# A change to a kernel

A Trainium2 kernel in raw Bass. Each change is traced through the code before it is run; then its result is given, and at the end why.

## The inputs

From the reference program:

~~~python
kernel_name = 'mk_prb_d2_jaxref_r8_1ff470'
~~~

The reference program's inputs, by name, type and shape:

~~~text
L0_attn_x: float32 [32, 256, 128]
L0_attn_Wq: float32 [128, 128]
L0_attn_bq: float32 [128]
L0_attn_Wk: float32 [128, 128]
L0_attn_bk: float32 [128]
L0_attn_Wv: float32 [128, 128]
L0_attn_bv: float32 [128]
L0_attn_Wo: float32 [128, 128]
L0_attn_bo: float32 [128]
L0_attn_g: float32 [16]
L0_attn_Wg1: float32 [64, 128]
L0_attn_bg1: float32 [64]
L0_attn_Wg2: float32 [16, 64]
L0_attn_bg2: float32 [16]
L0_ffn_Wr1: float32 [128, 32]
L0_ffn_br1: float32 [32]
L0_ffn_Wr2: float32 [32, 8]
L0_ffn_br2: float32 [8]
L0_ffn_Ws1: float32 [128, 512]
L0_ffn_bs1: float32 [512]
L0_ffn_Ws2: float32 [512, 128]
L0_ffn_bs2: float32 [128]
L0_ffn_We1: float32 [8, 128, 512]
L0_ffn_be1: float32 [8, 512]
L0_ffn_We2: float32 [8, 512, 128]
L0_ffn_be2: float32 [8, 128]
L1_attn_A_re: float32 [128, 64]
L1_attn_A_im: float32 [128, 64]
L1_attn_log_dt: float32 [128]
L1_attn_C_re: float32 [128, 64]
L1_attn_C_im: float32 [128, 64]
L1_attn_D: float32 [128]
L1_attn_W_out: float32 [128, 256]
L1_attn_b_out: float32 [256]
L1_attn_gamma: float32 [128]
L1_attn_beta: float32 [128]
L1_ffn_attn_nw: float32 [128]
L1_ffn_attn_nb: float32 [128]
L1_ffn_wg: float32 [128, 8]
L1_ffn_inter_w: float32 [8, 128, 512]
L1_ffn_inter_b: float32 [8, 512]
L1_ffn_output_w: float32 [8, 512, 128]
L1_ffn_output_b: float32 [8, 128]
L1_ffn_res_inter_w: float32 [128, 512]
L1_ffn_res_inter_b: float32 [512]
L1_ffn_res_output_w: float32 [512, 128]
L1_ffn_res_output_b: float32 [128]
L1_ffn_res_coef: float32 [128, 2]
~~~

## The kernel

This version passes the check below. Parts that the changes do not touch are left out, as marked.

~~~python
from contextlib import ExitStack, contextmanager
import numpy as np
import concourse.bass as bass
from concourse import mybir
F32 = mybir.dt.float32
F16 = mybir.dt.float16
ALU = mybir.AluOpType
ACT = mybir.ActivationFunctionType
AX = mybir.AxisListType
P = 128
B, T, D = 32, 256, 128
TOKENS = B * T
TILES = TOKENS // P
H, DK = 16, 8
HG = 64
E = 8
EA = E + 1
INTER = 512
KI = INTER // P
# ... lines 20 to 22 left out
GROUP = 4
GROUPS = TILES // GROUP
GN = GROUP * P
# ... lines 26 to 28 left out
LOW = 16
CH = 8
LEAD = 3
KPAD = P + T
WCOLS = E + 2
LOT = 256
LOTS = (2 * TOKENS // LOT + E, TOKENS // LOT)
UNROLL = 4
BLANK = 8
BLANK_CHUNKS = [(i, k) for i in range(2) for k in range(LOTS[i] * LOT // (BLANK * P))]
P_DOWN = INTER
P_BIAS = P_DOWN + KI * D
P_OUT = P_BIAS + KI
PACK = P_OUT + D
ROW_ID, ROW_DW, ROW_W2, ROW_E1 = D, D + 1, D + 2, D + 3
ROW = D + 4
# ... lines 45 to 49 left out
C_ID, C_TRI, C_JREV, C_LAG, C_MASK = 0, 128, 256, 264, 296
# ... lines 51 to 56 left out
R_END = R_BO + D
class Chain:
    def __init__(self, engine, sem, first=0):
        self.engine, self.sem, self.first, self.n = engine, sem, first, 0
# ... lines 61 to 65 left out
    def link(self, instruction):
        self.did(instruction)
        self.settle()
@contextmanager
def stage(nc, prefix, names):
    sems = {n: nc.alloc_semaphore(prefix + n) for n in names}
    with nc.Block() as block:
        yield sems, block
    nc.clear_and_free_semaphores(list(sems.values()))
    nc.all_engine_barrier()
def wait_from(engine, sem, value):
    if isinstance(value, int) and value <= 0:
        return
    engine.wait_ge(sem, value)
def staggered(engine, steps, count=GROUPS, buffers=2):
# ... lines 81 to 93 left out
def build(nc, a, out):
    with ExitStack() as ctx:
        def sb(name, shape, dt=F32):
            return ctx.enter_context(nc.sbuf_tensor(name, shape, dt))
        ps = ctx.enter_context(nc.psum_tensor("ps", [P, 8, 512], F32))
        stream = sb("stream", [P, TILES, D])
        xT = sb("xT", [P, TOKENS])
        cst = sb("cst", [P, C_END])
        rows = sb("rows", [P, R_END])
# ... lines 103 to 109 left out
        slots = sb("slots", [P, 2, TILES], mybir.dt.int32)
        table = sb("table", [P, LOTS[0]])
        table_int = sb("table_int", [P, LOTS[0]], mybir.dt.int32)
        slot_dram = [nc.dram_tensor(f"slots{i}", [(LOTS[i] * LOT + i * TOKENS), ROW], F32).ap() for i in range(2)]
        y_dram = [nc.dram_tensor(f"y{i}", [3 * TOKENS + LOTS[i] * LOT, D], F32).ap() for i in range(2)]
        kernel_dram = nc.dram_tensor("conv_kernel", [P, KPAD], F32).ap()
        ident = cst[:, C_ID:C_ID + P]
        m = dict(ps=ps, stream=stream, xT=xT, cst=cst, rows=rows, ident=ident, ident16=ident16,
                 weights=weights, power=power, post=post, kernel_dram=kernel_dram, rowbuf=rowbuf,
                 slots=slots, table=table, table_int=table_int, slot_dram=slot_dram, y_dram=y_dram,
                 xn=rowbuf[:, :, 0:D], ratio=ratio, pack0=pack0)
        m["blank"] = sb("blank", [P, BLANK, ROW])
        m["zero"] = sb("zero", [P, P])
        for name in ("cleared", "blanked", "kernel_stored", "toeplitz0", "toeplitz1", "toeplitz2"):
            m[name] = ctx.enter_context(nc.semaphore(name))
        m["packs_loaded"] = ctx.enter_context(nc.semaphore("packs_loaded"))
# ... lines 126 to 132 stand in the diff
        attention(nc, a, m)
        grouped(nc, a, m, 0)
# ... lines 135 to 144 stand in the diff
    C1 = 6.28125
    C2 = float(np.float32(np.round((TWO_PI - C1) * 2 ** 20) / 2 ** 20))
    C3 = float(np.float32(TWO_PI - C1 - C2))
    L2 = 2 * LOW
    QUADS = L2 // 4
# ... lines 150 to 153 left out
    with ExitStack() as ctx:
        def sb(name, shape, dt=F32):
            return ctx.enter_context(nc.sbuf_tensor(name, shape, dt))
# ... lines 157 to 170 left out
        bias = sb("b_router", [HG + R1, 1])
# ... lines 172 to 175 left out
        zero, blank, xn = m["zero"], m["blank"], m["xn"]
        sem, block = ctx.enter_context(stage(nc, "k_",
            ("s4_loaded", "cst_loaded", "rows_loaded", "w_loaded", "dt", "args", "expo", "sine", "pair", "pick",
                "dcol", "turned_pair", "copied", "product", "product_out", "zeroed", "cleaned", "blank", "chain",
                "ones", "power", "moments", "rstd", "xn_ready", "turned", "xT_ready", "hidden_ready", "relu_ready",
                "gelu_done", "logits") + tuple(f"x{i}" for i in range(LOADS))))
        are, aim, cre, cim = (s4[:, NS * i:NS * (i + 1)] for i in range(4))
        log_dt, skip = s4[:, 4 * NS:4 * NS + 1], s4[:, 4 * NS + 1:4 * NS + 2]
        per_load = TILES // LOADS
        tiles = lambda g: slice(g * GROUP, g * GROUP + GROUP)
        columns = lambda g: slice(g * GN, g * GN + GN)
        def store_kernel(sp):
            sp.wait_ge(sem["product_out"], ROUNDS)
            for h in range(8):
                own = slice(LOW * h, LOW * h + LOW)
                sp.dma_start(m["kernel_dram"][h::8, 0:T].rearrange("g (i j) -> i g j", j=LOW),
                                 product[own, :, own]).then_inc(m["kernel_stored"], 16)
        @block.sync
        def _(sp):
            sp.dma_start(s4[:, :], a["s4"]).then_inc(sem["s4_loaded"], 16)
            for i in range(LOADS):
                some = slice(i * per_load, (i + 1) * per_load)
                sp.dma_start(stream[:, some, :], a["x"].rearrange("(t p) d -> p t d", p=P)[:, some, :])\
                  .then_inc(sem[f"x{i}"], 16)
            sp.wait_ge(sem["blank"], 1)
            rows = BLANK * P
            for i, k in BLANK_CHUNKS:
                if (i, k) == (1, 0):
# ... lines 204 to 212 stand in the diff
            pool.memset(m["power"][:, :], -0.5).then_inc(sem["power"], 1)
            pool.memset(blank[:, :, :], 0.0).then_inc(sem["cleaned"], 1)
            pool.wait_ge(sem["cleaned"], 1)
            pool.memset(blank[:, :, ROW_E1:ROW], -1.0)
            pool.iota(blank[:, :, ROW_ID], pattern=[[1, BLANK]], base=2 * TOKENS, channel_multiplier=BLANK,
                      allow_small_or_imprecise_dtypes=True).then_inc(sem["blank"], 1)
            pool.memset(pick[:, :, :, :], 0.0).then_inc(sem["pick"], 1)
            pool.memset(zero[:, :], 0.0).then_inc(sem["zeroed"], 1)
            pool.wait_ge(sem["zeroed"], 1)
# ... lines 222 to 233 left out
        def _(act):
# ... lines 235 to 238 left out
            act.dma_start(m["rows"][:, :], a["rows"]).then_inc(sem["rows_loaded"], 16)
# ... lines 240 to 260 left out
                act.wait_ge(sem["turned"], g + 1)
# ... lines 262 to 264 left out
                act.wait_ge(sem["hidden_ready"], g + 1)
# ... lines 266 to 368 left out
            def normalise(g):
                u = g % 2
                dve.wait_ge(sem["rstd"], g + 1)
                for k in range(GROUP):
                    ins = ts(xn[:, g * GROUP + k, :], stream[:, g * GROUP + k, :], mv[:, u, k, 0:1],
                             rstd[:, u, k:k + 1], ALU.subtract, ALU.mult)
                ins.then_inc(sem["xn_ready"], 1)
# ... lines 376 to 420 left out
                ins.then_inc(sem["turned"], 1)
# ... lines 422 to 427 left out
                  .then_inc(sem["hidden_ready"], 1)
# ... lines 429 to 469 left out
    ps, cst = m["ps"], m["cst"]
    logits = ps[:, 4, :].rearrange("p (t e) -> p t e", e=E)
    with ExitStack() as ctx:
        def sb(name, shape, dt=F32):
            return ctx.enter_context(nc.sbuf_tensor(name, shape, dt))
# ... lines 475 to 482 left out
        before = sb("before2", [P, E, TILES])
        lots = sb("lots", [P, 4, E])
        reached = sb("reached", [P, LOTS[0], E])
        sem, block = ctx.enter_context(stage(nc, "t_",
            ("loaded", "args", "expo", "gate", "gated", "mask", "counts", "chain")))
        jrev = cst[:, C_JREV:C_JREV + E].unsqueeze(1).broadcast_to([P, TILES, E])
        @block.sync
        def _(sp):
            sp.dma_start(wg2[:, :], a["wg2"]).then_inc(sem["loaded"], 16)
            sp.dma_start(gb[:, :], a["gate_bias"]).then_inc(sem["loaded"], 16)
        @block.tensor
        def _(pe):
            pe.wait_ge(sem["loaded"], 32)
            pe.matmul(ps[:, 0, 0:B], wg2[:, :], m["hsum"][:, :], start=True, stop=True).then_inc(sem["gate"], 1)
            count(pe, m, sem, chosen, ones, (1, 2))
        @block.scalar
        def _(act):
            act.wait_ge(sem["loaded"], 32)
            act.wait_ge(sem["gate"], 1)
            act.activation(m["gate"][:, :], ps[:, 0, 0:B], ACT.Sigmoid, bias=gb[:, 0:1], scale=1.0 / T)
            act.activation(gs[:, :], gb[:, 1:2], ACT.Sigmoid).then_inc(sem["gated"], 1)
            act.wait_ge(sem["args"], 1)
            act.activation(z[:, :, :], z[:, :, :], ACT.Exp).then_inc(sem["expo"], 1)
            act.wait_ge(sem["args"], 2)
            act.activation(v[2][:, :], v[2][:, :], ACT.Exp, scale=0.5).then_inc(sem["expo"], 1)
# ... lines 508 to 542 left out
                c.link(dve.tensor_copy(m["slots"][:, choice, :], v[4][:, :]))
# ... lines 544 to 549 left out
def attention(nc, a, m):
    ps, stream, xT, ident, ident16 = m["ps"], m["stream"], m["xT"], m["ident"], m["ident16"]
    QUADS = H // 4
    OUT0, IN, PV, OUT1 = 4, 5, 6, 7
    with ExitStack() as ctx:
        def sb(name, shape, dt=F32):
            return ctx.enter_context(nc.sbuf_tensor(name, shape, dt))
# ... lines 557 to 567 left out
        on = sb("on", [P, 2, D])
        onT = sb("onT", [P, T])
        sem, block = ctx.enter_context(stage(nc, "a_",
            ("loaded", "v_zero", "v_ready", "qk_projected", "qk_ready", "v_projected", "v_taken", "squared", "summed",
                "norms", "normal", "highs", "stacked", "q_turned", "k_turned", "q_taken", "k_taken", "scores",
                "probs", "pv", "oT_ready", "out_turned", "rsum", "on_ready", "on_turned", "onT_ready", "mixed", "added",
                "scattered")))
# ... lines 575 to 579 left out
        def _(sp):
            sp.dma_start(wqkv[:, :], a["wqkv"]).then_inc(sem["loaded"], 16)
            sp.dma_start(wo[:, :], a["wo"]).then_inc(sem["loaded"], 16)
            sp.dma_start(m["packs"][:, :, :], a["experts0"][:, 0:E, :]).then_inc(m["packs_loaded"], 16)
            sp.dma_start(m["pack0"][:, :], a["experts0"][:, E, :]).then_inc(m["pack0_loaded"], 16)
# ... lines 585 to 653 left out
                    pe.wait_ge(sem["added"], b)
# ... lines 655 to 703 left out
            pe.wait_ge(sem["loaded"], 32)
# ... lines 705 to 707 left out
        def _(act):
            def exponent(b, p):
# ... lines 710 to 712 left out
                act.activation(probs[:, p % 4, :, :, :].rearrange("p j k t -> p j (k t)"),
                               ps[:, 2 * (p % 2):2 * (p % 2) + 2, :], ACT.Exp,
                               scale=DK ** -0.5).then_inc(sem["probs"], 1)
# ... lines 716 to 728 left out
        @block.gpsimd
        def _(pool):
# ... lines 731 to 737 stand in the diff
                    scatter(b, n)
            pool.wait_ge(sem["scattered"], 16 * 2 * TILES)
        @block.vector
        def _(dve):
            rows = m["rows"]
            def take_out(b, half):
                dve.wait_ge(sem["pv"], b * QUADS + 2 * half + 2)
                if b:
                    dve.wait_ge(sem["out_turned"], b)
                dve.tensor_copy(oT[:, 2 * half:2 * half + 2, :], ps[:, PV, :].rearrange(
                    "p (g t) -> p g t", t=T)).then_inc(sem["oT_ready"], 1)
# ... lines 749 to 767 left out
                                  AX.X, ALU.add).then_inc(sem["summed"], 1)
            def roots(b):
                dve.wait_ge(sem["summed"], b + 1)
# ... lines 771 to 813 left out
            def gate(b):
                dve.wait_ge(sem["on_turned"], b + 1)
                dve.tensor_scalar(onT[:, :], ps[:, OUT0, 0:T], m["gate"][:, b:b + 1], None, ALU.mult)\
                   .then_inc(sem["onT_ready"], 1)
            def add(b):
                dve.wait_ge(sem["mixed"], b + 1)
                s = stream[:, 2 * b:2 * b + 2, :]
                dve.tensor_tensor(s, s, ps[:, OUT1, 0:T].rearrange("p (t d) -> p t d", d=D), ALU.add)\
                   .then_inc(sem["added"], 1)
# ... lines 823 to 857 left out
    pe.matmul(m["ps"][:, banks[1], :], ones[:, :], flat, start=True, stop=True).then_inc(sem["counts"], 1)
# ... lines 859 to 861 left out
        ins = dve.tensor_tensor_scan(before[:, e, :], ones[:, 0:TILES], totals[:, e, :], 0.0, ALU.mult, ALU.add)
# ... lines 863 to 868 left out
    where = m["slots"][:, choice, tile:tile + 1]
    return pool.indirect_dma_start(m["slot_dram"][layer], bass.IndirectOffsetOnAxis(ap=where, axis=0),
                                   m["rowbuf"][:, tile, :], None)
def grouped(nc, a, m, layer):
    ps, ident = m["ps"], m["ident"]
    lots = LOTS[layer]
    act_func = (ACT.Silu, ACT.Gelu_apprx_tanh)[layer]
    HALVES = LOT // P
    with ExitStack() as ctx:
        def sb(name, shape, dt=F32):
            return ctx.enter_context(nc.sbuf_tensor(f"{name}_{layer}", shape, dt))
        packs = m["packs"]
        own = sb("own", [P, UNROLL, PACK])
        nwb = sb("nwb_g", [P, 2])
        rows = sb("slot_rows", [P, UNROLL, HALVES, ROW])
        xs = sb("slot_x", [P, 2, LOT])
        hidden = sb("slot_h", [P, 2, KI, LOT])
        first = sb("first", [P, UNROLL, HALVES])
        weight = sb("weight", [P, UNROLL, HALVES])
        where = sb("where", [P, UNROLL, HALVES], mybir.dt.int32)
        y = sb("slot_y", [P, UNROLL, HALVES, D])
        sem, block = ctx.enter_context(stage(nc, f"r{layer}_",
            ["loaded", "own_ready", "turned", "x_ready", "upped", "hidden_ready", "downed",
                "first_ready", "picked", "weight_ready", "biased", "y_ready", "y_seen", "y_free"]
               + [f"rows{j}" for j in range(UNROLL)] + [f"sent{j}" for j in range(UNROLL)]))
        slots = m["slot_dram"][layer][0:lots * LOT, :].rearrange("(t p j) d -> p t (j d)", p=P, j=HALVES)
        @block.sync
        def _(sp):
            sp.dma_start(nwb[:, :], a["nwb"]).then_inc(sem["loaded"], 16)
            with sp.Fori(0, lots // UNROLL) as i:
                for j in range(UNROLL):
                    sp.wait_ge(sem["downed"], i * UNROLL + j + 1)
                    sp.wait_ge(sem["weight_ready"], i * UNROLL + j + 1)
                    sp.dma_start(rows[:, j, :, :].rearrange("p h d -> p (h d)"),
                                 slots[:, bass.ds(i * UNROLL + j, 1), :].rearrange("p t d -> p (t d)"))\
                      .then_inc(sem[f"rows{j}"], 16)
# ... lines 905 to 909 left out
                dve.wait_ge(sem["downed"], t + 1)
# ... lines 911 to 926 left out
                dve.wait_ge(sem["turned"], t + 1)
                dve.wait_ge(sem["upped"], (t + 1) * 2)
# ... lines 929 to 933 left out
                ins.then_inc(sem["x_ready"], 1)
            def put_y(t, j):
                dve.wait_ge(sem["weight_ready"], t + UNROLL + 1)
                dve.wait_ge(sem["downed"], t + UNROLL + 1)
                dve.tensor_tensor(y[:, j, :, :], ps[:, 6 + j % 2, 0:HALVES * D].rearrange("p (h d) -> p h d", d=D),
                                  own[:, j, P_OUT:PACK].unsqueeze(1).broadcast_to([P, HALVES, D]),
                                  ALU.add).then_inc(sem["biased"], 1)
                dve.wait_ge(sem["biased"], t + 1)
                for h in range(HALVES):
                    ins = dve.tensor_scalar(y[:, j, h, :], y[:, j, h, :], weight[:, j, h:h + 1], None, ALU.mult)
                ins.then_inc(sem["y_ready"], 1)
            dve.sem_inc(sem["x_ready"], 2)
            dve.sem_inc(sem["y_ready"], 2)
            dve.sem_inc(sem["weight_ready"], UNROLL)
            dve.wait_ge(sem["loaded"], 16)
# ... lines 949 to 954 left out
                pool.wait_ge(sem["y_ready"], t + 3)
# ... lines 956 to 967 left out
            pe.sem_inc(sem["downed"], UNROLL)
            pe.sem_inc(sem["upped"], 4)
            def turn(t, j):
                pe.wait_ge(sem[f"rows{j}"], rows_loaded(t, j))
                pe.wait_ge(sem["x_ready"], t + 1)
                for h in range(HALVES):
                    ins = pe.transpose(ps[:, 4 + j % 2, P * h:P * h + P], rows[:, j, h, 0:D], ident)
                ins.then_inc(sem["turned"], 1)
            def make_hidden(t, j):
                pe.wait_ge(sem["x_ready"], t + 3)
                pe.wait_ge(sem["own_ready"], t + 1)
                pe.wait_ge(sem["hidden_ready"], t + 1)
# ... lines 980 to 983 left out
                        ins.then_inc(sem["upped"], 1)
            def make_out(t, j):
                pe.wait_ge(sem["hidden_ready"], t + 3)
                pe.wait_ge(sem["y_ready"], t + 1)
                for h in range(HALVES):
                    for k in range(KI):
                        n = INTER + D * k
                        ins = pe.matmul(ps[:, 6 + j % 2, P * h:P * h + P], hidden[:, j % 2, k, P * h:P * h + P],
                                        own[:, j, n:n + D], start=(k == 0), stop=(k == KI - 1))
                ins.then_inc(sem["downed"], 1)
# ... lines 994 to 1007 left out
def shared0_and_gate1(nc, a, m):
    ps, stream, xT, ident, z = m["ps"], m["stream"], m["xT"], m["ident"], m["xn"]
    pack = m["pack0"]
    BUFFERS = 2
    EARLY = 12
    with ExitStack() as ctx:
        def sb(name, shape, dt=F32):
            return ctx.enter_context(nc.sbuf_tensor(name, shape, dt))
# ... lines 1016 to 1032 left out
        def _(sp):
            sp.dma_start(wg[:, :], a["wg"]).then_inc(sem["loaded"], 16)
            sp.dma_start(nwb[:, :], a["nwb"]).then_inc(sem["loaded"], 16)
            for g in range(GROUPS):
                if g >= BUFFERS:
                    sp.wait_ge(sem["consumed"], g - BUFFERS + 1)
                for c in range(2):
                    sp.dma_start(routed[:, g % BUFFERS, c, :, :], y[c][:, tiles(g), :])\
                      .then_inc(sem[f"routed{g % BUFFERS}"], 16)
            for q in range(LEAD):
                load_toeplitz(sp, m, q)
# ... lines 1044 to 1068 left out
            def make_out(g):
                pe.wait_ge(sem["hidden_ready"], (g + 1) * KI)
                if g:
                    pe.wait_ge(sem["summed"], g)
                for t in range(GROUP):
                    for k in range(KI):
                        n = P_DOWN + D * k
                        ins = pe.matmul(ps[:, 4, P * t:P * t + P], hidden[:, g % 2, k, P * t:P * t + P],
                                        pack[:, n:n + D], start=(k == 0), stop=(k == KI - 1))
                ins.then_inc(sem["downed"], 1)
# ... lines 1079 to 1140 left out
        def _(dve):
            c = Chain(dve, sem["chain"])
            tt, ts = dve.tensor_tensor, dve.tensor_scalar
            def add_routed(g):
                r = routed[:, g % BUFFERS]
                dve.wait_ge(sem[f"routed{g % BUFFERS}"], 32 * (g // BUFFERS + 1))
                c.link(tt(r[:, 0], r[:, 0], r[:, 1], ALU.add))
                tt(stream[:, tiles(g), :], stream[:, tiles(g), :], r[:, 0], ALU.add).then_inc(sem["consumed"], 1)
# ... lines 1149 to 1164 left out
            def add_and_measure(g):
# ... lines 1166 to 1179 left out
                raised, own = spread[:, u, 0, :], spread[:, u, 1, :]
# ... lines 1181 to 1183 left out
                ts(own, own, EPS_NW, None, ALU.add).then_inc(sem["raised"], 1)
# ... lines 1185 to 1188 left out
            add_routed(0)
            for g in range(GROUPS):
                add_and_measure(g)
                if g + 1 < GROUPS:
                    add_routed(g + 1)
# ... lines 1194 to 1227 stand in the diff
    for k in range(GROUP):
        ins = dve.bn_stats(stats[:, k, :], tile_of(source, first + k))
# ... lines 1230 to 1249 left out
    pool.wait_ge(sem["raised"], g + 1)
    pool.tensor_tensor(rstd, rstd, power[:, 0:GROUP], ALU.pow).then_inc(sem["rstd"], 1)
# ... lines 1252 to 1258 stand in the diff
    CHUNKS, QUADS = D // CH, CH // 4
    SHARED_OUT = 3
# ... lines 1261 to 1266 stand in the diff
        hidden = sb("h1", [P, 2, KI, GN])
        result = sb("result1", [P, GROUP, D])
# ... lines 1269 to 1274 stand in the diff
        token = cst[:, C_TOKEN:C_TOKEN + TILES]
        late = toeplitz[:, :, :, :].rearrange("p b c t -> p (b c t)")
        glu = late[:, 0:3 * GROUP * 2 * D].rearrange("p (u k d) -> p u k d", u=3, d=2 * D)
        n = 3 * GROUP * 2 * D
        z = late[:, n:n + 3 * GN].rearrange("p (u k d) -> p u k d", u=3, d=D)
        yT = late[:, n + 3 * GN:n + 5 * GN].rearrange("p (u n) -> p u n", u=2)
        early = lambda i, e: m["y"][:, 512 * i:512 * i + 64 * e].rearrange("p (t e) -> p t e", e=e)
        gates, mask, place, slot = (early(i, E) for i in range(4))
        before = m["y"][:, 2048:2560].rearrange("p (e t) -> p e t", e=E)
        coef = early(5, 2)
# ... lines 1285 to 1292 stand in the diff
                "normal", "scaled", "added", "scattered")))
        tiles = lambda g: slice(g * GROUP, g * GROUP + GROUP)
        @block.sync
# ... lines 1296 to 1306 stand in the diff
                if q >= 2:
                    pool.wait_ge(sem["convolved"], q - 1)
                for t in range(2):
                    ins = pool.tensor_tensor(
                        xc[:, q % 2, :, t, :], z0[:, t::2, q * CH:q * CH + CH].rearrange("p b c -> p c b"),
                        m["ratio"][:, t::2].unsqueeze(1).broadcast_to([P, CH, B]), ALU.mult)
                ins.then_inc(sem["xc_ready"], 1)
            def scatter(first, n):
                pool.wait_ge(sem["slots"], 1)
                for t in range(first, first + n):
                    scatter_tile(pool, m, 1, t, 0).then_inc(sem["scattered"], 16)
# ... lines 1318 to 1322 left out
            def add(g):
                pool.wait_ge(sem["scaled"], g + 1)
                pool.wait_ge(sem["evicted"], g + 1)
                some = stream[:, tiles(g), :]
                pool.tensor_tensor(some, some, z[:, g % 3, :, :], ALU.add).then_inc(sem["added"], 1)
# ... lines 1328 to 1333 left out
            done = 24
            for g in range(GROUPS + 3):
# ... lines 1336 to 1339 left out
                if done < TILES:
                    scatter(done, 3)
                    done += 3
                    if done + 3 > TILES:
# ... lines 1344 to 1349 stand in the diff
                pe.wait_ge(m[f"toeplitz{q % LEAD}"], 16 * (q // LEAD + 1))
                pe.wait_ge(sem["xc_ready"], q + 1)
                if q >= 2:
                    pe.wait_ge(sem["yb_ready"], q - 1)
                for k in range(QUADS):
                    bank = ps[:, CONV[q % 2], k * T:k * T + T]
# ... lines 1356 to 1363 left out
                ins.then_inc(sem["convolved"], 1)
            def turn(q):
                pe.wait_ge(sem["yb_ready"], q + 1)
                if q < 2:
                    pe.wait_ge(sem["slots"], 1)
                else:
                    pe.wait_ge(sem["placed"], q - 1)
                for t in range(2):
                    for k in range(QUADS):
                        first = (t * QUADS + k) * P
                        ins = pe.transpose(ps[:, TURNED[q % 2], first:first + P], yb[:, q % 2, k, P * t:P * t + P],
# ... lines 1375 to 1389 stand in the diff
                for t in range(GROUP):
# ... lines 1391 to 1405 stand in the diff
                if g == 0:
                    pe.wait_ge(sem["placed"], CHUNKS)
# ... lines 1408 to 1412 left out
            def project(g):
                pe.wait_ge(sem["yT_ready"], g + 1)
                if g:
                    pe.wait_ge(sem["biased"], g)
# ... lines 1417 to 1434 left out
            done = 11
            for g in range(GROUPS):
                turn_y(g)
                half(done)
                done += 1
                project(g)
# ... lines 1441 to 1447 stand in the diff
            def take_chunk(q):
                act.wait_ge(sem["convolved"], q + 1)
                if q >= 2:
                    act.wait_ge(sem["turned"], q - 1)
# ... lines 1452 to 1468 stand in the diff
                if g >= 2:
                    act.wait_ge(sem["projected"], g - 1)
                else:
                    act.wait_ge(sem["convolved"], CHUNKS)
                act.activation(yT[:, g % 2, :], ps[:, GLU_TURN[g % 2], :], ACT.Gelu_apprx_tanh)\
                   .then_inc(sem["yT_ready"], 1)
            def gate(g):
                act.wait_ge(sem["biased"], g + 1)
                act.activation(glu[:, g % 3, :, D:2 * D], glu[:, g % 3, :, D:2 * D], ACT.Tanh, scale=0.5)\
                   .then_inc(sem["tanh"], 1)
            def normalise(g):
                u = g % 3
                act.wait_ge(sem["offset"], g + 1)
                if g >= 3:
                    act.wait_ge(sem["added"], g - 2)
                for k in range(GROUP):
                    ins = act.activation(z[:, u, k, :], glu[:, u, k, 0:D], ACT.Identity,
                                         bias=offset[:, u, k:k + 1], scale=rstd[:, u, k:k + 1])
                ins.then_inc(sem["normal"], 1)
            act.wait_ge(sem["args"], 1)
# ... lines 1489 to 1495 stand in the diff
            take_chunk(1)
            for q in range(2, CHUNKS):
                take_chunk(q)
                if q % 2:
# ... lines 1500 to 1523 stand in the diff
            tt, ts, stt = dve.tensor_tensor, dve.tensor_scalar, dve.scalar_tensor_tensor
            wide = lambda t: t.unsqueeze(2).broadcast_to([P, TILES, E])
            def choose():
                jrev = cst[:, C_JREV:C_JREV + E].unsqueeze(1).broadcast_to([P, TILES, E])
# ... lines 1528 to 1555 left out
            def put_chunk(q):
# ... lines 1557 to 1561 left out
                ins.then_inc(sem["placed"], 1)
            def evict(g):
                dve.wait_ge(sem["downed"], g + 1)
                if g:
                    dve.wait_ge(sem["evicted"], g)
                tt(result[:, :, :], ps[:, SHARED_OUT, :].rearrange("p (k d) -> p k d", d=D),
                   pack[:, P_OUT:PACK].unsqueeze(1).broadcast_to([P, GROUP, D]), ALU.add).then_inc(sem["summed"], 1)
                dve.wait_ge(sem["summed"], g + 1)
                for k in range(GROUP):
                    t = g * GROUP + k
                    ins = stt(stream[:, t, :], result[:, k, :], weights[:, t, E:E + 1], stream[:, t, :],
# ... lines 1573 to 1582 stand in the diff
                    dve.wait_ge(sem["normal"], g - 2)
                tt(glu[:, g % 3, :, :], ps[:, GLU[0]:GLU[0] + 2, :].rearrange("p k (j d) -> p (k j) d", d=2 * D),
                   rows[:, R_BOUT:R_BOUT + 2 * D].unsqueeze(1).broadcast_to([P, GROUP, 2 * D]), ALU.add)\
                    .then_inc(sem["biased"], 1)
            def gate_and_measure(g):
# ... lines 1588 to 1590 left out
                stt(value, glu[:, u, :, D:2 * D], 1.0, value, ALU.add, ALU.mult).then_inc(sem["gated"], 1)
# ... lines 1592 to 1599 left out
                ts(rstd[:, u, :], mv[:, u, :, 1], 4 * EPS, None, ALU.add).then_inc(sem["raised"], 1)
            def make_offset(g):
                u = g % 3
                dve.wait_ge(sem["rstd"], g + 1)
                c.link(tt(offset[:, u, :], mv[:, u, :, 0], rstd[:, u, :], ALU.mult))
                tt(offset[:, u, :], zeros[:, :], offset[:, u, :], ALU.subtract).then_inc(sem["offset"], 1)
            def scale(g):
                dve.wait_ge(sem["normal"], g + 1)
                tt(z[:, g % 3, :, :], z[:, g % 3, :, :],
                   rows[:, R_GAMMA:R_GAMMA + D].unsqueeze(1).broadcast_to([P, GROUP, D]), ALU.mult)\
# ... lines 1610 to 1616 stand in the diff
                if q % 2:
                    half(3 + q // 2 - 1)
            put_chunk(CHUNKS - 2)
# ... lines 1620 to 1645 stand in the diff
    c[:, C_TRI:C_TRI + P] = np.triu(np.ones((P, P)), 1)
    c[:, C_JREV:C_JREV + E] = E - np.arange(E)
    down = np.arange(LOW)[::-1]
    c[:, C_LAG:C_LAG + 2 * LOW] = np.concatenate([down, LOW * down])
    c[:, C_COUNT:C_COUNT + LOTS[0]] = np.arange(LOTS[0])
# ... lines 1651 to 1654 left out
def arrange(i):
# ... lines 1656 to 1659 left out
    def pack(up, shared_up, down, shared_down, bias, shared_bias, out, shared_out):
# ... lines 1661 to 1688 left out
    return {k: np.ascontiguousarray(v) for k, v in r.items()}
def kernel(**inputs):
    import concourse.bacc as bacc
    from concourse.bass_utils import run_bass_kernel_spmd
# ... lines 1693 to 1699 stand in the diff
~~~

## The check

Each version is built for the chip and then run in the instruction-level simulator with its race detector on. The run must end, and the outputs must be finite and agree with the reference within bounds. A version can fail by a data race, a semaphore race, a deadlock, NaN or inf, wrong values, a read of memory that it has not written, or a refusal by the build. The simulator fills memory that was never written with NaN and refuses most reads of bytes that still belong to an earlier tile. The race detector takes semaphore waits and drains, with what follows from them, as order. Queue order serves between TensorE's matmuls and transposes, except in the row-tile case below; on another engine it does not order a compute instruction's write after an earlier compute instruction's read, whatever the distance. It also counts as data races, when nothing orders them, two engines on one PSUM bank and 32-partition quadrant, reads included; two matmuls from different row tiles of one tiling mode into one bank and quadrant; and two Pool instructions in which different Q7 cores both read or both write the same 16 partitions, the cores being counted from each operand's start partition. A wait on an engine's compute instruction covers its earlier compute instructions. Most reads of SBUF or PSUM bytes last written under another tensor's name are refused, padding included.

## Change 1, to the kernel above

~~~diff
--- before.py
+++ after.py
@@ -126,7 +126,7 @@
         m["pack0_loaded"] = ctx.enter_context(nc.semaphore("pack0_loaded"))
         m["hsum"] = sb("hsum", [HG, B])
         m["gate"] = sb("gate", [P, B])
-        head(nc, a, m)
+        head(nc, a, m, out)
         m["packs"] = sb("packs", [P, E, PACK])
         m["y"] = m["packs"][:, :, :].rearrange("p e n -> p (e n)")[:, 0:TILES * D]
         top2(nc, a, m)
@@ -135,10 +135,8 @@
         with ExitStack() as layer:
             m["toeplitz"] = layer.enter_context(nc.sbuf_tensor("toeplitz", [P, LEAD, CH, T], F32))
             shared0_and_gate1(nc, a, m)
-            middle(nc, a, m)
-        grouped(nc, a, m, 1)
-        add_routed(nc, m, out.rearrange("(t p) d -> p t d", p=P))
-def head(nc, a, m):
+            middle(nc, a, m, out)
+def head(nc, a, m, out):
     ps, cst, stream, xT, ident = m["ps"], m["cst"], m["stream"], m["xT"], m["ident"]
     MAGIC = 1.5 * 2.0 ** 23
     TWO_PI = 2 * np.pi
@@ -204,9 +202,8 @@
                     store_kernel(sp)
                 sp.dma_start(m["slot_dram"][i][rows * k:rows * (k + 1), :].rearrange("(p j) d -> p j d", p=P),
                              blank[:, :, :]).then_inc(m["blanked"], 16)
-            for k in range(TOKENS // rows):
-                sp.dma_start(m["y_dram"][1][rows * k:rows * (k + 1), :].rearrange("(p j) d -> p j d", p=P),
-                             blank[:, :, 0:D]).then_inc(m["cleared"], 16)
+            sp.dma_start(out[TOKENS:TOKENS + rows, :].rearrange("(p j) d -> p j d", p=P),
+                         blank[:, :, 0:D]).then_inc(m["cleared"], 16)
             sp.wait_ge(m["kernel_stored"], 16 * (1 + 8))
         @block.gpsimd
         def _(pool):
@@ -731,7 +728,7 @@
             def scatter(b, n):
                 pool.wait_ge(sem["probs"], b * PAIRS + 2 * n + 1)
                 scatter_tile(pool, m, 0, 2 * b + n // 2, n % 2).then_inc(sem["scattered"], 16)
-            pool.wait_ge(m["cleared"], 16 * (TOKENS // (BLANK * P)))
+            pool.wait_ge(m["cleared"], 16)
             pool.wait_ge(m["blanked"], 16 * len(BLANK_CHUNKS))
             for b in range(B):
                 for n in range(4):
@@ -1194,34 +1191,6 @@
                 normalise(g)
             take_logits(7, 0, EARLY)
             take_logits(5, EARLY, GROUPS)
-def add_routed(nc, m, out):
-    stream = m["stream"]
-    buffers = 4
-    with ExitStack() as ctx:
-        routed = ctx.enter_context(nc.sbuf_tensor("routed1", [P, buffers, GROUP, D], F32))
-        sem, block = ctx.enter_context(stage(nc, "z_", ["added", "stored"] + [f"routed{u}" for u in range(buffers)]))
-        y = m["y_dram"][1][0:TOKENS, :].rearrange("(t p) d -> p t d", p=P)
-        @block.sync
-        def _(sp):
-            def load(g, u):
-                wait_from(sp, sem["added"], g - buffers + 1)
-                sp.dma_start(routed[:, u, :, :], y[:, bass.ds(g * GROUP, GROUP), :]).then_inc(sem[f"routed{u}"], 16)
-            staggered(sp, [(load, 0)], GROUPS, buffers)
-        @block.vector
-        def _(dve):
-            def add(g, u):
-                dve.wait_ge(sem[f"routed{u}"], g * (16 // buffers) + (16 - 16 // buffers * u))
-                tiles = stream[:, bass.ds(g * GROUP, GROUP), :]
-                dve.tensor_tensor(tiles, tiles, routed[:, u, :, :], ALU.add).then_inc(sem["added"], 1)
-            staggered(dve, [(add, 0)], GROUPS, buffers)
-        @block.scalar
-        def _(act):
-            def store(g, u):
-                act.wait_ge(sem["added"], g + 1)
-                tiles = bass.ds(g * GROUP, GROUP)
-                act.dma_start(out[:, tiles, :], stream[:, tiles, :]).then_inc(sem["stored"], 16)
-            staggered(act, [(store, 0)], GROUPS, buffers)
-            act.wait_ge(sem["stored"], 16 * GROUPS)
 def tile_of(t, k):
     return t[:, bass.ds(k, 1), :].rearrange("p k d -> p (k d)")
 def moments(dve, sem, g, source, first, stats, mv, rstd, post, eps):
@@ -1252,7 +1221,7 @@
 def load_toeplitz(sp, m, q):
     src = bass.AP(m["kernel_dram"].tensor, q * (CH * KPAD), [[1, P], [KPAD, CH], [1, T]])
     sp.dma_start(m["toeplitz"][:, q % LEAD, :, :], src).then_inc(m[f"toeplitz{q % LEAD}"], 16)
-def middle(nc, a, m):
+def middle(nc, a, m, out):
     ps, stream, xT, ident, rows, cst = m["ps"], m["stream"], m["xT"], m["ident"], m["rows"], m["cst"]
     weights, z0, toeplitz, pack = m["weights"], m["xn"], m["toeplitz"], m["pack0"]
     y = m["y"].rearrange("p (t h) -> p t h", h=D)
@@ -1261,6 +1230,10 @@
     CONV, TURNED = (4, 5), (6, 7)
     GLU_TURN, GLU = (4, 7), (5, 6)
     COUNTS = (6, 7)
+    ROW_TURN = (4, 5)
+    ROW_BUFFERS, SENDS = 3, 4
+    ALL = 2 * GROUPS
+    PER = GROUPS // E
     with ExitStack() as ctx:
         def sb(name, shape, dt=F32):
             return ctx.enter_context(nc.sbuf_tensor(name, shape, dt))
@@ -1269,6 +1242,7 @@
         xc = sb("xc", [P, 2, CH, 2, B])
         yb = sb("yb", [P, 2, QUADS, T])
         w_out = sb("w_out", [P, 2 * D])
+        nwb = sb("nwb1", [P, 2])
         stats, mv = sb("stats2", [P, GROUP, 6]), sb("mv2", [P, 3, GROUP, 2])
         rstd, offset = sb("rstd2", [P, 3, GROUP]), sb("offset2", [P, 3, GROUP])
         zeros = sb("zeros4", [P, GROUP])
@@ -1285,8 +1259,17 @@
         ones = m["y"][:, 3072:3072 + P]
         v = [m["y"][:, 3584 + 64 * i:3584 + 64 * i + 64] for i in range(4)]
         total = m["y"][:, 4096:4096 + E]
+        rows1 = xT[:, 0:ROW_BUFFERS * GROUP * ROW].rearrange("p (u k d) -> p u k d", u=ROW_BUFFERS, d=ROW)
+        n = ROW_BUFFERS * GROUP * ROW
+        xs = xT[:, n:n + 2 * GN].rearrange("p (u n) -> p u n", u=2)
+        n += 2 * GN
+        routed = xT[:, n:n + SENDS * GN].rearrange("p (u k d) -> p u k d", u=SENDS, d=D)
+        where = sb("where1", [P, SENDS, GROUP], mybir.dt.int32)
+        slots = m["slot_dram"][1][0:TOKENS, :].rearrange("(g p k) d -> g p (k d)", p=P, k=GROUP)
+        final = out[0:TOKENS, :].rearrange("(t p) d -> p t d", p=P)
         sem, block = ctx.enter_context(stage(nc, "m_",
-            ("loaded", "xc_ready", "convolved", "yb_ready", "turned", "placed",
+            tuple(f"rows{j}" for j in range(ROW_BUFFERS)) + tuple(f"sent{j}" for j in range(SENDS)) +
+            ("stored", "rows_turned", "x_ready", "y_biased", "y_ready", "loaded", "xc_ready", "convolved", "yb_ready", "turned", "placed",
                 "upped", "hidden_ready", "downed", "summed", "evicted",
                 "args", "expo", "mask", "counts", "chain", "slots", "zeros",
                 "y_turned", "yT_ready", "projected", "biased", "tanh", "gated", "stats", "raised", "rstd", "offset",
@@ -1296,11 +1279,32 @@
         def _(sp):
             sp.dma_start(pack[:, :], a["experts1"][:, E, :]).then_inc(sem["loaded"], 16)
             sp.dma_start(w_out[:, :], a["w_out"]).then_inc(sem["loaded"], 16)
+            sp.dma_start(nwb[:, :], a["nwb"]).then_inc(sem["loaded"], 16)
             for q in range(LEAD, CHUNKS):
                 sp.wait_ge(sem["convolved"], q - LEAD + 1)
                 load_toeplitz(sp, m, q)
+            def store(g):
+                sp.wait_ge(sem["added"], g + 1)
+                sp.dma_start(final[:, tiles(g), :], stream[:, tiles(g), :]).then_inc(sem["stored"], 16)
+            def load_rows(r):
+                if r >= ROW_BUFFERS:
+                    sp.wait_ge(sem["y_ready"], r - ROW_BUFFERS + 1)
+                sp.dma_start(rows1[:, r % ROW_BUFFERS, :, :].rearrange("p k d -> p (k d)"), slots[r, :, :])\
+                  .then_inc(sem[f"rows{r % ROW_BUFFERS}"], 16)
+            for g in range(GROUPS - 6):
+                store(g)
             sp.wait_ge(sem["y_turned"], GROUPS)
-            sp.dma_start(m["packs"][:, :, :], a["experts1"][:, 0:E, :]).then_inc(m["packs_loaded"], 16)
+            for e in range(E):
+                sp.dma_start(m["packs"][:, e, :], a["experts1"][:, e, :]).then_inc(m["packs_loaded"], 16)
+            sp.wait_ge(sem["scattered"], 16 * TILES)
+            sp.wait_ge(sem["upped"], GROUPS // 2 * KI)
+            for r in range(ROW_BUFFERS):
+                load_rows(r)
+            for g in range(GROUPS - 6, GROUPS):
+                store(g)
+            for r in range(ROW_BUFFERS, GROUPS):
+                load_rows(r)
+            sp.wait_ge(sem["stored"], 16 * GROUPS)
         @block.gpsimd
         def _(pool):
             def take_chunk(q):
@@ -1344,6 +1348,15 @@
                         scatter(done, TILES - done)
                         done = TILES
             pool.wait_ge(sem["scattered"], 16 * TILES)
+            pool.wait_ge(sem["stored"], 16 * GROUPS)
+            for r in range(GROUPS):
+                pool.wait_ge(sem["y_ready"], r + 1)
+                for k in range(GROUP):
+                    pool.indirect_dma_start(
+                        out, bass.IndirectOffsetOnAxis(ap=where[:, r % SENDS, k:k + 1], axis=0),
+                        routed[:, r % SENDS, k, :], None, compute_op=ALU.add).then_inc(sem[f"sent{r % SENDS}"], 16)
+            for j in range(SENDS):
+                pool.wait_ge(sem[f"sent{j}"], 16 * GROUP * (GROUPS // SENDS))
         @block.tensor
         def _(pe):
             def convolve(q):
@@ -1375,15 +1388,23 @@
                                            ident)
                 ins.then_inc(sem["turned"], 1)
             def make_hidden(g):
+                r = g - GROUPS
                 if g == 0:
-                    pe.wait_ge(sem["loaded"], 32)
+                    pe.wait_ge(sem["loaded"], 48)
+                if r >= 0:
+                    pe.wait_ge(sem["x_ready"], r + 1)
+                    pe.wait_ge(m["packs_loaded"], 16 + 16 * (r // PER + 1))
+                    own, x = m["packs"][:, r // PER, :], xs[:, r % 2, :]
+                else:
+                    own, x = pack, xT[:, g * GN:g * GN + GN]
                 for k in range(KI):
                     n = g * KI + k
                     if n >= 3:
                         pe.wait_ge(sem["hidden_ready"], n - 2)
-                    pe.matmul(ps[:, n % 3, :], pack[:, P * k:P * k + P], xT[:, g * GN:g * GN + GN],
+                    pe.matmul(ps[:, n % 3, :], own[:, P * k:P * k + P], x,
                               start=True, stop=True).then_inc(sem["upped"], 1)
             def make_out(g):
+                own = m["packs"][:, (g - GROUPS) // PER, :] if g >= GROUPS else pack
                 pe.wait_ge(sem["hidden_ready"], (g + 1) * KI)
                 if g:
                     pe.wait_ge(sem["summed"], g)
@@ -1391,15 +1412,27 @@
                     for k in range(KI):
                         n = P_DOWN + D * k
                         ins = pe.matmul(ps[:, SHARED_OUT, P * t:P * t + P], hidden[:, g % 2, k, P * t:P * t + P],
-                                        pack[:, n:n + D], start=(k == 0), stop=(k == KI - 1))
+                                        own[:, n:n + D], start=(k == 0), stop=(k == KI - 1))
                 ins.then_inc(sem["downed"], 1)
+            def turn_rows(r):
+                pe.wait_ge(sem[f"rows{r % ROW_BUFFERS}"], 16 * (r // ROW_BUFFERS + 1))
+                if r < 2:
+                    pe.wait_ge(sem["biased"], GROUPS)
+                else:
+                    pe.wait_ge(sem["x_ready"], r - 1)
+                for k in range(GROUP):
+                    ins = pe.transpose(ps[:, ROW_TURN[r % 2], P * k:P * k + P],
+                                       rows1[:, r % ROW_BUFFERS, k, 0:D], ident)
+                ins.then_inc(sem["rows_turned"], 1)
             def half(i):
                 if i == 0:
                     make_hidden(0)
-                elif i == 2 * GROUPS - 1:
-                    make_out(GROUPS - 1)
+                elif i == 2 * ALL - 1:
+                    make_out(ALL - 1)
                 elif i % 2:
                     make_hidden((i + 1) // 2)
+                    if GROUPS <= (i + 1) // 2 + 1 < ALL:
+                        turn_rows((i + 1) // 2 + 1 - GROUPS)
                 else:
                     make_out(i // 2 - 1)
             def turn_y(g):
@@ -1441,7 +1474,7 @@
                 if g in (5, 11):
                     half(done)
                     done += 1
-            for i in range(done, 2 * GROUPS):
+            for i in range(done, 2 * ALL):
                 half(i)
         @block.scalar
         def _(act):
@@ -1452,17 +1485,18 @@
                 act.copy(yb[:, q % 2, :, :], ps[:, CONV[q % 2], :].rearrange("p (j t) -> p j t", t=T)[:, :, ::-1])\
                    .then_inc(sem["yb_ready"], 1)
             def activate(g):
+                own = m["packs"][:, (g - GROUPS) // PER, :] if g >= GROUPS else pack
                 if g >= 2:
                     act.wait_ge(sem["downed"], g - 1)
                 for k in range(KI):
                     n = g * KI + k
                     act.wait_ge(sem["upped"], n + 1)
                     act.activation(hidden[:, g % 2, k, :], ps[:, n % 3, :], ACT.Gelu_apprx_tanh,
-                                   bias=pack[:, P_BIAS + k:P_BIAS + k + 1]).then_inc(sem["hidden_ready"], 1)
+                                   bias=own[:, P_BIAS + k:P_BIAS + k + 1]).then_inc(sem["hidden_ready"], 1)
             def half(i):
                 if i == 0:
                     activate(0)
-                elif i % 2 and i < 2 * GROUPS - 1:
+                elif i % 2 and i < 2 * ALL - 1:
                     activate((i + 1) // 2)
             def take_yT(g):
                 act.wait_ge(sem["y_turned"], g + 1)
@@ -1489,7 +1523,7 @@
             act.activation(gates, gates, ACT.Exp).then_inc(sem["expo"], 1)
             act.wait_ge(sem["args"], 2)
             act.activation(coef, coef, ACT.Exp).then_inc(sem["expo"], 1)
-            act.wait_ge(sem["loaded"], 32)
+            act.wait_ge(sem["loaded"], 48)
             take_chunk(0)
             half(0)
             half(1)
@@ -1500,24 +1534,23 @@
                     half(3 + q // 2 - 1)
             half(10)
             done = 11
-            for g in range(GROUPS + 2):
-                if g < GROUPS:
-                    take_yT(g)
-                if 1 <= g <= GROUPS:
+            for g in range(GROUPS):
+                take_yT(g)
+                if g >= 1:
                     gate(g - 1)
-                if g < GROUPS:
-                    half(done)
-                    done += 1
+                half(done)
+                done += 1
                 if g >= 2:
                     normalise(g - 2)
                 if g in (5, 11):
                     half(done)
                     done += 1
-                if g >= GROUPS - 1:
-                    for i in range(2):
-                        if done < 2 * GROUPS:
-                            half(done)
-                            done += 1
+            half(done)
+            gate(GROUPS - 1)
+            normalise(GROUPS - 2)
+            normalise(GROUPS - 1)
+            for i in range(done + 1, 2 * ALL):
+                half(i)
         @block.vector
         def _(dve):
             c = Chain(dve, sem["chain"])
@@ -1573,10 +1606,29 @@
                               ALU.mult, ALU.add)
                 ins.then_inc(sem["evicted"], 1)
             def half(i):
-                if i == 2 * GROUPS - 1:
-                    evict(GROUPS - 1)
-                elif i and i % 2 == 0:
+                if i and i % 2 == 0:
                     evict(i // 2 - 1)
+            def take_rows(r):
+                dve.wait_ge(sem["rows_turned"], r + 1)
+                if r >= 2:
+                    dve.wait_ge(sem["upped"], (GROUPS + r - 1) * KI)
+                if r >= SENDS:
+                    dve.wait_ge(sem[f"sent{r % SENDS}"], 16 * GROUP * (r // SENDS))
+                some = rows1[:, r % ROW_BUFFERS, :, :]
+                stt(where[:, r % SENDS, :], some[:, :, ROW_ID], -float(TOKENS), some[:, :, ROW_W2], ALU.add, ALU.add)
+                ts(xs[:, r % 2, :], ps[:, ROW_TURN[r % 2], :], nwb[:, 0:1], nwb[:, 1:2], ALU.mult, ALU.add)\
+                    .then_inc(sem["x_ready"], 1)
+            def put_y(r):
+                dve.wait_ge(sem["downed"], GROUPS + r + 1)
+                some = routed[:, r % SENDS, :, :]
+                tt(some, ps[:, SHARED_OUT, :].rearrange("p (k d) -> p k d", d=D),
+                   m["packs"][:, r // PER, P_OUT:PACK].unsqueeze(1).broadcast_to([P, GROUP, D]), ALU.add)\
+                    .then_inc(sem["summed"], 1)
+                dve.wait_ge(sem["summed"], GROUPS + r + 1)
+                for k in range(GROUP):
+                    ins = ts(routed[:, r % SENDS, k, :], routed[:, r % SENDS, k, :],
+                             rows1[:, r % ROW_BUFFERS, k, ROW_DW:ROW_DW + 1], None, ALU.mult)
+                ins.then_inc(sem["y_ready"], 1)
             def add_bias(g):
                 dve.wait_ge(sem["projected"], g + 1)
                 if g >= 3:
@@ -1610,7 +1662,7 @@
                     .then_inc(sem["scaled"], 1)
             c.did(dve.memset(zeros[:, :], 0.0))
             choose()
-            dve.wait_ge(sem["loaded"], 32)
+            dve.wait_ge(sem["loaded"], 48)
             half(2)
             for q in range(2, CHUNKS):
                 put_chunk(q - 2)
@@ -1620,26 +1672,32 @@
             half(10)
             put_chunk(CHUNKS - 1)
             done = 11
-            for g in range(GROUPS + 3):
+            for g in range(GROUPS):
                 if g >= 3:
                     scale(g - 3)
-                if 1 <= g <= GROUPS:
+                if g >= 1:
                     gate_and_measure(g - 1)
-                if g < GROUPS:
-                    half(done)
-                    done += 1
-                if 1 <= g <= GROUPS:
+                half(done)
+                done += 1
+                if g >= 1:
                     make_offset(g - 1)
-                if g < GROUPS:
-                    add_bias(g)
+                add_bias(g)
                 if g in (5, 11):
                     half(done)
                     done += 1
-                if g >= GROUPS:
-                    for i in range(2):
-                        if done < 2 * GROUPS:
-                            half(done)
-                            done += 1
+            scale(GROUPS - 3)
+            gate_and_measure(GROUPS - 1)
+            make_offset(GROUPS - 1)
+            take_rows(0)
+            evict(GROUPS - 2)
+            scale(GROUPS - 2)
+            scale(GROUPS - 1)
+            take_rows(1)
+            evict(GROUPS - 1)
+            for r in range(GROUPS):
+                if r + 2 < GROUPS:
+                    take_rows(r + 2)
+                put_y(r)
 def constants():
     c = np.zeros((P, C_END), np.float32)
     c[:, C_ID:C_ID + P] = np.eye(P)
@@ -1693,7 +1751,7 @@
     arrays = arrange(inputs)
     nc = bacc.Bacc("TRN2", target_bir_lowering=False, num_devices=1)
     a = {k: nc.dram_tensor("in_" + k, v.shape, F32, kind="ExternalInput").ap() for k, v in arrays.items()}
-    out = nc.dram_tensor("out", (TOKENS, D), F32, kind="ExternalOutput").ap()
+    out = nc.dram_tensor("out", (TOKENS + BLANK * P, D), F32, kind="ExternalOutput").ap()
     build(nc, a, out)
     r = run_bass_kernel_spmd(nc, [{"in_" + k: v for k, v in arrays.items()}], core_ids=[0])
-    return np.asarray(r.results[0]["out"]).reshape(B, T, D)
+    return np.asarray(r.results[0]["out"])[0:TOKENS].reshape(B, T, D)
~~~

### Trace

1. Hunks in order.
- build/head: `out` is passed down; `grouped(nc, a, m, 1)` and `add_routed` go.
- head sync: the clear of `y_dram[1]` becomes one clear of `out[TOKENS:TOKENS+1024]`; attention's `cleared` wait drops to 16.
- `add_routed` is deleted.
- middle: banks `ROW_TURN = (4, 5)`; `rows1`, `xs`, `routed` are views of `xT`; `where1` and `nwb1` are new; semaphores `rows0..2`, `sent0..3`, `stored`, `rows_turned`, `x_ready`, `y_ready` (and the unused `y_biased`) are added.
- SP: stores of `stream`, eight pack loads on `packs_loaded`, row loads. Pool: accumulating indirect sends into `out`.
- PE, ACT, DVE: on PE and ACT `half` runs to `2 * ALL` = 64; `turn_rows`, `take_rows`, `put_y` are new.
- kernel: `out` has 9216 rows and the result is sliced.

2. Blank rows. `blank[:, :, 0:D]` is zero when `blank` is signalled. The clear adds 16 to `cleared`, and pool waits for 16. Blank ids are 16384 + 0..1023. `where` subtracts 8192, giving 8192..9215, inside `out`. The lines writing ROW_ID and ROW_W2 for layer-1 tokens are left out.

3. Does `xT` reuse overwrite live columns? GROUPS = 16. `rows1` takes 3*4*132 = 1584 columns, `xs` 1584..2607, `routed` 2608..4655. SP waits `upped` >= 32, so `make_hidden` 0..7 has read columns 0..4095. `xs` is first written in `take_rows(0)` after `rows_turned` 1, which follows `make_hidden(15)` on PE. `routed` comes later still. All stay under the name xT, and by these waits the overlays are ordered.

4. PSUM. `turn_rows(0)` waits `biased` 16, so bank 5's last GLU read is finished. Bank 4 was last read by `take_yT(14)`, and `project(14)` made PE wait for `yT_ready` 15. Later, `turn_rows(r)` waits `x_ready` r-1, which means `take_rows(r-2)` has read that bank. Bank 3 is covered by `summed`: `make_out(16)` waits 16, from `evict(15)`.

5. Deadlock at the seam? PE's loop leaves done = 11+16+2 = 29.
- PE: half(29) is `make_hidden(15)` and `turn_rows(0)`; half(30) `make_out(14)`; half(31) `make_hidden(16)`, `turn_rows(1)`; half(32) `make_out(15)`.
- DVE: `scale(13)`, measure 15, `take_rows(0)`, `evict(14)`, `scale(14)`, `scale(15)`, `take_rows(1)`, `evict(15)`.
- ACT: `activate(15)`, `gate(15)`, `normalise(14)` and `(15)`, then `activate(16)`.

`rows0` needs stores 0..9 (`added` 10), `y_turned` 16 and 64 scatters, none of which needs `take_rows`. Stores 10..15 need `evict(15)`, which needs only row loads 0 and 1, issued earlier. No cycle shows here.

6. Middle and last trips. `load_rows(3)` waits `y_ready` 1, from `put_y(0)` after `make_out(16)` at half(34); `turn_rows(3)` is at half(35). `take_rows(4)` waits `sent0` >= 64, for which pool needs `stored` 256; those stores are issued before `load_rows(3)`. PE ends with half(59) `turn_rows(15)`, half(61) `make_hidden(31)`, half(63) `make_out(31)`. Counts match: 16 turns, 16 takes, 16 puts, and each `sent` ends at 16*4*4 = 256.

7. Slot reuse. `xs[r % 2]` is rewritten after `upped` (16+r-1)*4, i.e. after `make_hidden(16+r-2)`. `rows1` is reloaded after `put_y(r-3)`. `where` and `routed` are rewritten after the full count of `sent` for send r-4. The in-place multiply waits for `summed`. These slots are protected.

8. Can two sends touch one row of `out`? Real tokens are distinct, but blank ids repeat every 1024 slots, so sends r and r+2 may share rows. `put_y(r+2)` comes after `take_rows(r+4)`, which waits for send r, so most pairs are ordered. At the tail there is no `take_rows(16)` or `(17)`: sends 12/14 and 13/15 are unordered. The Trainium skill's DMA page warns that an accumulate beside another write of the same bytes needs the earlier semaphore. This bites only if the last two experts both have blank slots at matching offsets, which the inputs decide.

9. Pack loads. Previously one DMA delivered all packs for +16. Now:
`for e in range(E): sp.dma_start(m["packs"][:, e, :], ...).then_inc(m["packs_loaded"], 16)`
with no wait between them. Attention's load had already contributed 16. PE waits
`pe.wait_ge(m["packs_loaded"], 16 + 16 * (r // PER + 1))`.
PER = 2. For r = 0 the wait is 32, for r = 2 it is 48, for r = 8 it is 96, and for r = 14 it is 144. Only 144 is the total of everything issued.

10. Does 32 mean that expert 0 has landed? Each load spans 128 partitions, so it is split over up to 16 engines, each adding one on finishing. The Trainium skill's DMA page states that completion is not FIFO per issuing engine, and that two in-flight DMAs sharing a semaphore let the later one's early increments fill the earlier one's count. Sixteen increments beyond the base may thus be, for example, twelve from expert 0 and four from expert 1.

Is there another order? Between loads SP has no wait. At r = 0 PE's other waits are `x_ready` 1 and `hidden_ready`; `x_ready` comes through `rows0`, another DMA, which says nothing about pack completion. So the wait at 32 can be met by different increments, and `own[:, P * k:P * k + P]` may be read before it lands. The same holds for 48 through 128.

11. Contrast with neighbouring semaphores: x loads use `x{i}`, rows use `rows{j}`, sends use `sent{j}`; `stored` and `scattered` are awaited from SP and pool here only at 256 and 1024, their full totals. `loaded` at 48 is the full total of three loads. Only `packs_loaded` is awaited at partial counts with several loads in flight.

12. Weighing. The partial `packs_loaded` wait exists on every schedule and is reached at `make_hidden(16)`, before any send. The blank-row overlap comes later and depends on routing. Space, order of halves and slot reuse showed no fault. The forecast is a semaphore race at the `packs_loaded` wait of 32, with the unordered read of `packs` as its data side.

Verdict before the run: it fails with a semaphore race (chance of passing: 10 in 100).

### Result

The version failed with a data race.

~~~text
RaceCondition: Single-core race (core 0)
READ(out) without proper synchronization with prior op WRITE(out) that updates m_sent1 to 208, but this READ only waited on m_sent1 >= 192 since its last clear or decrement (183 increments before that are not counted). Both are SDMA packets (numbered per (queue, engine) ring, over the whole run, in the order their producers registered them): prior is packet #388 on SWDGE queue 0 (qPoolDynamic) engine 2; current is packet #396 on SWDGE queue 0 (qPoolDynamic) engine 2: same ring (engine 2), but no packet from #388 up to (not including) #396 carries DMB, and a bit on the later packet itself order [cut]
Prior Instruction I-11625 :  PL DMACopy out=[dt.float32@out_set:[[128, 9216], [1, 128]]] in=[dt.float32@xT_set+3120:[[8192, 128], [1, 128]], dt.int32@where1_set+4:[[16, 128], [1, 1]], R[Pool_last_index_11623]] queue=qPoolDynamic mode=Copy oob_is_err=True cce_op=AluOpType.add single_packet=False ant_dge_precooked=False  update:S[m_sent1]+=16
Current Instruction I-11651 :  PL DMACopy out=[dt.float32@out_set:[[128, 9216], [1, 128]]] in=[dt.float32@xT_set+4144:[[8192, 128], [1, 128]], dt.int32@where1_set+12:[[16, 128], [1, 1]], R[Pool_last_index_11649]] queue=qPoolDynamic mode=Copy oob_is_err=True cce_op=AluOpType.add single_packet=False ant_dge_precooked=False  update:S[m_sent3]+=16
~~~

## Trying a fix

Step 8 found it: `m_sent1` 208 is send 13's first DMA, the `m_sent3` reader is send 15, and 192 is `take_rows(13)`'s wait. Pool must await send r-2 itself. Steps 9 and 10 name another early completion count, `packs_loaded`, mended with its full total.

~~~diff
--- before.py
+++ after.py
@@ -1352,4 +1352,6 @@
             for r in range(GROUPS):
                 pool.wait_ge(sem["y_ready"], r + 1)
+                if r >= 2:
+                    pool.wait_ge(sem[f"sent{(r - 2) % SENDS}"], 16 * GROUP * ((r - 2) // SENDS + 1))
                 for k in range(GROUP):
                     pool.indirect_dma_start(
@@ -1394,5 +1396,5 @@
                 if r >= 0:
                     pe.wait_ge(sem["x_ready"], r + 1)
-                    pe.wait_ge(m["packs_loaded"], 16 + 16 * (r // PER + 1))
+                    pe.wait_ge(m["packs_loaded"], 16 + 16 * E)
                     own, x = m["packs"][:, r // PER, :], xs[:, r % 2, :]
                 else:
~~~

Send 15 now waits for `sent1` at 256 and send 14 for `sent0` at 256, so both tail pairs are ordered. Neighbouring sends hold different blank ids. Each awaited send is already issued, and its semaphore rises again only after the wait. The `packs_loaded` total of 144 is issued before any row load, so no cycle arises. The remaining risk is a fault hidden after the sends, such as wrong values from left-out lines that set `ROW_ID` or `ROW_W2`. Chance of passing: 85 in 100.

The patched version passed the check.

The patched version passed, though it was not run on a chip. The Pool wait cures the fault for the check; it gives up any overlap of sends 12/14 and 13/15. "Pool must await send r-2 itself" is too wide: through r=13, `take_rows(r+2)` already orders it. The `packs_loaded` hunk, untested alone, mends no fault: `turn_rows(0)`'s full `rows0` wait already covers the packs.

## Why change 1 failed

The Trainium skill's DMA page decides: an accumulating DMA beside another access of the same bytes needs the earlier semaphore. Sharing a ring does not order a read or a write after an earlier write, and the accumulate's read of `out` is what the message names. Before the change, `add_routed` summed on the Vector engine, and each tile was stored to `out` once.

On a chip the overlap falls on rows that `[0:TOKENS]` discards, and a blank's zero `ROW_DW` makes each addend zero, so the result is unharmed.

On a chip. Only the checker objects to this; by the code and the pages no harm to the result on a chip follows (not run).

The trace in hindsight. Step 8 had the cause: "sends 12/14 and 13/15 are unordered". It was put aside as something "which the inputs decide". Yet each expert has 1024 slots (PER = 2 groups of 512), so two underfilled experts leave blanks at matching offsets at their ends. That slots fill from the front rests on lines that are left out, and the message does not print the shared row.

Step 10 went wrong: "`x_ready` comes through `rows0`, another DMA, which says nothing about pack completion". SP issues `load_rows(0)` after all eight pack loads, and PE waits for its full 16 in `turn_rows(0)`, before `make_hidden(16)`. All these loads span 128 partitions, hence k = 16. By the skill's DMA page each engine's increment lands only after that engine's earlier writes, so all packs have landed by then. With k = 16 for every load, the page's not-FIFO caution about a later DMA on fewer engines does not apply. Step 11's "with several loads in flight" is false for the same reason: when PE reaches the wait at 32, all eight loads have landed.

The failing run had already passed every partial `packs_loaded` wait when it reached send 15, and its message named the sends. Step 12 thus ranked a closed suspicion above the open one.

To carry over. When several accumulating scatters can reach the same row, as padding does here, check that every pair sharing a row is ordered, including the last sends whose buffer slots nobody reuses. Before blaming a partial DMA count, look for a full wait, ahead of the wait on that count, on a DMA issued later on the same queue that, like the earlier ones, uses all 16 engines.
